# A change to a kernel

A Trainium2 kernel in raw Bass. Each change is traced through the code before it is run; then its result is given, and at the end why.

## The inputs

From the reference program:

~~~python
kernel_name = 'mk_adaln_d1_jaxref_r4_7e2388'
~~~

The reference program's inputs, by name, type and shape:

~~~text
L0_attn_query: float32 [4, 2048, 256]
L0_attn_Wq: float32 [256, 256]
L0_attn_Wk: float32 [256, 256]
L0_attn_Wv: float32 [256, 256]
L0_attn_Wo: float32 [256, 256]
L0_attn_lambda_q1: float32 [8]
L0_attn_lambda_k1: float32 [8]
L0_attn_lambda_q2: float32 [8]
L0_attn_lambda_k2: float32 [8]
L0_attn_subln_w: float32 [16]
L0_ffn_weight: float32 [256, 256]
L0_c: float32 [4, 256]
L0_wmod: float32 [256, 1536]
~~~

## The kernel

This version passes the check below. Parts that the changes do not touch are left out, as marked.

~~~python
from contextlib import ExitStack
import numpy as np
import concourse.bass as bass
from concourse import mybir
ALU = mybir.AluOpType
ACT = mybir.ActivationFunctionType
AX = mybir.AxisListType
# ... lines 8 to 20 stand in the diff
SQUARE_PAIR = float(np.array([SQUARE, SQUARE], np.float16).view(np.float32)[0])
def wait_alone(eng, sem, value, passed):
    eng.wait_ge(sem, value)
    eng.sem_inc(passed, 1)
class Chain:
    def __init__(self, eng, sem, start, passed=None):
        self.eng, self.sem, self.start, self.count, self.passed = eng, sem, start, 0, passed
    def then(self, instruction):
        self.count += 1
        instruction.then_inc(self.sem, 1)
        self.eng.wait_ge(self.sem, self.start + self.count)
        if self.passed:
            self.eng.sem_inc(self.passed, 1)
def adaln_diff_attention(nc, x, wqT, wkT, wvT, woT, lq1, lk1, lq2, lk2, subln, wfT, cT, wmod, out):
    B, T, E = x.shape
# ... lines 36 to 38 left out
    NS = 2 * NH
    NG = NS // 4
    CH = 512
# ... lines 42 to 44 left out
    EC = E // P
    HEADS = 4
    WIDE = 3
    RING = 2
    PRING = 7
# ... lines 50 to 60 left out
    BODY = 2 * UNITS
# ... lines 62 to 67 left out
    KS_ROWS = KQ + 1
    assert KS_ROWS <= 32
    FIRST_TILES = (2, 3, 0, 1)
    BOX = NC + 1
# ... lines 72 to 74 left out
    LAMBDA_INIT = float(0.8 - 0.6 * np.exp(-0.3 * 12))
    SCALING = float(np.float32(HD ** -0.5))
# ... lines 77 to 80 left out
    M_BLOCKS = 3
# ... lines 82 to 90 left out
    def part(p):
        return [p // 2 * NB + u for u in ((5, 6, 7, 8) if p % 2 else (0, 1, 2, 3))]
    A_TURN = [part(p) for p in range(7)] + [close(3 * NB + 7)]
    E_TURN = [close(3 * NB + 13), close(4 * NB + 3), part(10), close(5 * NB + 7), part(12), close(6 * NB + 14)]
# ... lines 95 to 101 left out
    def outputs(p):
        return [part(p), part(p + 1), part(p + 3), part(p + 4), part(p + 5), part(p + 6)]
    def steps_of(body):
        b, gp = body // GP, body % GP
        turn = gp == GP - 1 and b < B - 1
        at = {}
        def put(kind, job, tables):
            for i, units in enumerate(tables):
                for p, u in enumerate(units):
                    assert u not in at, (body, kind, i, u)
                    at[u] = (kind, job, i, p)
        if b < B - 1:
            put("a", body + NC, A_TURN if turn else [part(p) for p in (range(A_STEPS) if b else A_FIRST[body > 0])])
# ... lines 115 to 119 left out
        else:
            for tc, places in enumerate(E_LATE):
                for i, p in enumerate(places):
                    if p >= 4 * SEGS - 2:
                        if body == LAST and p in E_LAST:
                            put("e", b * NC + tc, [()] * i + [E_LAST[p]])
                    elif LATE + p // (2 * SEGS) == body:
                        put("e", b * NC + tc, [()] * i + [part(p % (2 * SEGS))])
        if turn:
            for i, u in enumerate(M_TURN):
                assert u not in at, (body, "m", i, u)
                at[u] = ("m", b + 1, i, PIECES - 1)
        return at
    S_LINKS, S_BOTH, E_LINKS = 4, 2, 2
# ... lines 134 to 140 stand in the diff
        if k in (0, ALL_SEGS - 1):
            return 0
        if turn and seg >= 3:
            return {3: 1, 5: 1, 7: 1}.get(seg, 0)
        light = {("a", 0): 1, ("a", 1): 1, ("a", 6): 2, ("a", 7): 2, ("e", 0): 2, ("e", 2): 1, ("e", 3): 1, ("e", 4): 2, ("e", 5): 2}
        steps = {step[0:3:2] for u, step in steps_of(k // SEGS).items() if u // NB == seg}
        normed = norm_at(k // SEGS) // NB == seg and k // SEGS + 1 < (B - 1) * GP
        return 2 if sum(light.get(step, 3) for step in steps) <= 5 and not normed else 1
    SHARED = [shared(k) for k in range(ALL_SEGS)]
    SHARES = [sum(SHARED[:k]) for k in range(ALL_SEGS + 1)]
    SEG_BANKS = NB * HEADS
    BATCH_BANKS = GP * SEGS * SEG_BANKS
    BATCH_SLOTS = -(-BATCH_BANKS // WIDE)
    BATCH_UNITS = GP * BODY
# ... lines 155 to 176 left out
    D_ORDER = {n: i for i, n in enumerate(D_BANKS)}
# ... lines 178 to 180 left out
    def key_order(k, j):
        units = [u for u in range(NB) if bank_id(k, u, j) not in D_ORDER]
        for at, places in zip(D_AT, d_places(k)):
            for u, head in places:
                if head == j:
                    units.insert(at, u)
# ... lines 187 to 197 left out
    def schedule():
        groups_at, steps_at, closed_at = [], [], {}
        g, queue, rest, closed, lead = 0, [], False, -APART, 0
        for s in range(ALL_SLOTS):
# ... lines 202 to 204 left out
            for n in slot_banks(s):
                if n % HEADS == HEADS - 1:
                    step = steps_of(n // HEADS // BODY).get(n // HEADS % BODY)
                    if step:
                        queue.append(step)
# ... lines 210 to 221 left out
                lead -= PIECE
                done.append(queue.pop(0))
                if done[-1][3] == PIECES - 1:
                    closed_at.setdefault(unit_of(s), []).append((s, *done[-1][0:3]))
                    closed = s
            lead = min(lead, LEAD_TWO if mixed else LEAD_THREE)
            groups_at.append(made)
            steps_at.append(done)
        return groups_at, steps_at, closed_at, g
    GROUPS_AT, STEPS_AT, CLOSED_AT, GROUPS_LEFT = schedule()
# ... lines 232 to 238 stand in the diff
    def evacuation(s, kind, i):
        return 815 if kind == "a" and i < 2 or kind == "e" and i in (2, 3) else 850 if kind == "m" else 700
    def first_slot(kind, job, i, start):
        return next((s for s in range(start, ALL_SLOTS) if any(step == (kind, job, i, 0) for step in STEPS_AT[s])), ALL_SLOTS)
    def order_of(b):
        order, later, clock, before = [], [], 0, b * BATCH_UNITS - 1
        def put(entry, cost):
            nonlocal clock
            order.append(entry)
            clock += cost
            if entry[0] == "sums" and (entry[1] % 2 or entry[1] == ALL_SEGS - 2):
                later.append((slot_of((entry[1] + 1) * SEG_BANKS) + 12, clock + 3300, 900, ("norms", entry[1])))
# ... lines 251 to 257 stand in the diff
                due = first_slot("e", entry[2], 2, entry[4])
                later.append((due - EARLY, 0, 2300, ("e_stats", entry[2])))
            elif entry[0] == "e_stats":
                due = first_slot("e", entry[1], 2, 0)
                later.append((due - 2, clock + 1300, 1400, ("e_apply", entry[1])))
            elif entry[0] == "a_stats":
                later.append((first_slot("a", entry[1], 0, 0), clock + 1300, 1400, ("a_apply", entry[1])))
        def fill(until, slot):
            while later:
                later.sort(key=lambda task: task[0])
                shares = [task for task in later if task[3][0] == "share"]
                heads = [task for task in later if task not in shares or task is shares[0]]
                ready = [task for task in heads if task[0] <= slot] or [task for task in heads if task[1] <= clock and clock + task[2] <= until + OVER]
                if not ready:
                    return
                later.remove(ready[0])
                put(ready[0][3], ready[0][2])
        if b:
            later.append((b * BATCH_SLOTS + 12, STARTS[b * BATCH_SLOTS] + 9000, 900, ("norms", b * GP * SEGS - 1)))
        clock = STARTS[b * BATCH_SLOTS]
        def flush_shares():
            for task in sorted((task for task in later if task[3][0] == "share"), key=lambda task: task[3]):
                later.remove(task)
                put(task[3], task[2])
        for s in range(b * BATCH_SLOTS, (b + 1) * BATCH_SLOTS):
# ... lines 283 to 285 left out
            if first:
# ... lines 287 to 289 left out
                if u == (8 if body == LATE - 2 else 2 * NB + 12) and (body % GP == 0 and b > 0 or body == LATE):
                    later.append((s + 10, 0, 1250, ("gates", b - 1 if body % GP == 0 else b)))
                if u == norm_at(body) and body + 1 < (B - 1) * GP:
                    later.append((s + 12, 0, 2300, ("a_stats", body + 1 + NC)))
# ... lines 294 to 305 left out
            at = start + 400 + (1000 if GROUPS_AT[s] else 0)
            for g in GROUPS_AT[s]:
                if g % NB == NB - 1 and g // NB % (GP * SEGS) < GP * SEGS - 1:
                    fill(at, s)
                    clock = max(clock, at)
                    put(("sums", g // NB), 3370 if g // NB % 2 else 2270)
            for p, step in enumerate(STEPS_AT[s]):
                if step[3] == PIECES - 1:
                    fill(at + 430 * (p + 1), s)
                    clock = max(clock, at + 430 * (p + 1))
                    put(("evacuate", *step[0:3], s), evacuation(s, step[0], step[2]))
# ... lines 317 to 346 left out
    k_scr = nc.dram_tensor("k_scr", [B, E, ROWS, T], F16, kind="Internal").ap()
    v_scr = nc.dram_tensor("v_scr", [B, NG, P, NB, 2 * VW], F32, kind="Internal").ap()
    m_scr = nc.dram_tensor("m_scr", [B, NS, T], F16, kind="Internal").ap()
    attn_scr = nc.dram_tensor("attn_scr", [B, E, T], F32, kind="Internal").ap()
    mod_scr = nc.dram_tensor("mod_scr", [B, 2, E], F32, kind="Internal").ap()
    with ExitStack() as ctx:
        def sb(name, shape, dt=F32):
            return ctx.enter_context(nc.sbuf_tensor(name, shape, dt))
        def sem(name):
            return ctx.enter_context(nc.semaphore(name))
        ident = sb("ident", [P, P])
# ... lines 358 to 363 stand in the diff
        c_exp = sb("c_exp", [P, EC, B])
        silu = sb("silu", [P, EC, B])
        cols_sb = sb("cols_sb", [P, 4, EC, B])
        gates = sb("gates", [P, 4, E])
        mod_sb, gate_abs, gate_sign = gates[0:B, 0:2, :], gates[0:B, 2, :], gates[0:B, 3, :]
        w_sum = sb("w_sum", [P, 1])
        w_scale = sb("w_scale", [P, 1])
        w_half = sb("w_half", [P, 2])
        w_low = sb("w_low", [P, EC, E])
        lam_in = sb("lam_in", [P, 4, HD])
# ... lines 374 to 382 left out
        probs = sb("probs", [P, PRING, WIDE, CH])
# ... lines 384 to 395 left out
        d_y = sb("d_y", [P, 2 * CH])
        d_n = gates[:, :, :].rearrange("p k e -> p (k e)")
# ... lines 398 to 428 left out
        m_flag = sb("m_flag", [1, 1], mybir.dt.int32)
# ... lines 430 to 438 left out
        p_parts = (a_parts, probs[:, :, :, :].rearrange("p s i c -> p (s i c)").bitcast(F16)[:, 0:4 * PARTS * CH].rearrange("p (i k t) -> p i k t", i=4, k=PARTS))
# ... lines 440 to 445 left out
        ps = ctx.enter_context(nc.psum_tensor("ps", [P, 8, 512], F32))
        pv = ps[:, 6, :]
        aux = ps[:, 7, :]
# ... lines 449 to 457 left out
            return (pv, aux)[h][:, h * Q:(h + 1) * Q]
        def score_bank(n):
            return slot_of(n) % RING * WIDE + place_in(n)
        def probs_of(n):
            if n in D_ORDER:
                block, half = divmod(D_ORDER[n] - 2 * SHARES[n // SEG_BANKS], 2)
                return d_probs[:, block, half, :]
            return probs[:, slot_of(n) % PRING, place_in(n), :]
        def exps_of(s):
            places = [place_in(n) for n in slot_banks(s) if n not in D_ORDER]
# ... lines 468 to 473 stand in the diff
        qkv_loaded = sem("qkv_loaded")
        out_loaded = sem("out_loaded")
        cols_product = sem("cols_product")
        cols_done = sem("cols_done")
        late_product = sem("late_product")
        p_turned = sem("p_turned")
        p_turned_read = sem("p_turned_read")
        p_projected = sem("p_projected")
        p_projected_read = sem("p_projected_read")
        p_bounded = sem("p_bounded")
# ... lines 484 to 546 left out
        exp_done = sem("exp_done")
# ... lines 548 to 560 left out
        d_read = sem("d_read")
        d_chain = sem("d_chain")
        d_done = sem("d_done")
        block = ctx.enter_context(nc.Block())
        @block.sync
        def _(sp):
# ... lines 567 to 626 left out
            def attention_store(body, segments):
                sp.wait_ge(seg_done, body * SEGS + segments[-1] + 1)
                for at in segments:
                    group, tc = group_of(body, at), place_of(body, at)[1]
                    for h in range(2):
                        rows, row = slice((group * 2 + h) * VD, (group * 2 + h + 1) * VD), (at % 2) * 64 + h * 32
# ... lines 633 to 640 left out
            def m_store(b, stored):
                for k in range(NC):
                    at = slice(k * CH, (k + 1) * CH)
                    sp.dma_start(m_scr[bass.ds(b, 1), :, at].rearrange("o h t -> (o h) t"), m_parts[:, at]).then_inc(stored, DMA)
# ... lines 645 to 784 left out
            def last_store(first, n, evacuated):
                sp.wait_ge(last_evacuated, evacuated)
                t = (NC - 1) * CH + first * P
                sp.dma_start(out[B - 1:B, t:t + n * P, :].rearrange("o (n p) e -> p (o n) e", p=P), e_x[:, first:first + n, :]).then_inc(last_stored, DMA)
            last_store(0, 2, 3)
            last_store(2, 1, 4)
            last_store(3, 1, 5)
            sp.wait_ge(e_stored, B * NC * DMA)
            sp.wait_ge(last_stored, 3 * DMA)
        @block.gpsimd
        def _(pool):
# ... lines 796 to 801 stand in the diff
            nc.gpsimd.affine_select(out=ident[:, :], in_=ident[:, :], compare_op=ALU.not_equal, fill=1.0, base=0,
                                    pattern=[[-1, P]], channel_multiplier=1).then_inc(ident_set, 1)
            pool.wait_ge(ident_set, 2)
            nc.gpsimd.tensor_copy(ident_h[:, :], ident[:, :]).then_inc(ident_set, 1)
            nc.gpsimd.memset(head_mask[:, :], 1.0).then_inc(ident_set, 1)
            pool.wait_ge(ident_set, 4)
            nc.gpsimd.affine_select(out=head_mask[:, :], in_=head_mask[:, :], compare_op=ALU.is_ge, fill=0.0, base=0,
                                    pattern=[[-HD, NS // EC]], channel_multiplier=1).then_inc(ident_set, 1)
            pool.wait_ge(ident_set, 5)
            nc.gpsimd.affine_select(out=head_mask[:, :], in_=head_mask[:, :], compare_op=ALU.is_ge, fill=0.0, base=HD - 1,
                                    pattern=[[HD, NS // EC]], channel_multiplier=-1).then_inc(ident_set, 1)
# ... lines 813 to 816 left out
            def a_split_parts(job, i):
                src = a_qk[:, i, :]
                link = Chain(pool, a_pool_chain, (job - NC) * 4 + i)
# ... lines 820 to 823 left out
                nc.gpsimd.tensor_tensor(a_parts[:, i, 1, :], src, a_parts[:, i, 0, :], ALU.subtract).then_inc(a_split, 1)
# ... lines 825 to 836 left out
            def low(tc, p):
                i = FIRST_TILES[p]
                pool.wait_ge(p_head, tc * 4 + p + 1)
                nc.gpsimd.tensor_tensor(first_parts(tc, i)[:, 1, :], a_qk[:, i, :], first_parts(tc, i)[:, 0, :], ALU.subtract).then_inc(a_split, 1)
# ... lines 841 to 848 left out
            for b in range(B):
                if b == B - 1:
                    pool.wait_ge(m_evacuated, B * M_STEPS)
                    for tile in keys[2:]:
                        nc.gpsimd.memset(tile.bitcast(F32), SQUARE_PAIR).then_inc(late_cleared, 1)
                held, shares = [], SHARES[b * GP * SEGS]
                for what, *task in order_of(b):
                    if what == "a_stats":
                        a_power(task[0])
                    elif what == "e_stats":
                        e_power(task[0])
                    elif what == "sums" and (task[0] % 2 and task[0] < ALL_SEGS - 1 or task[0] == ALL_SEGS - 2):
                        rows = slice(0, P if task[0] % 2 else 64)
                        pool.wait_ge(seg_ms_done, task[0] // 2 + 1)
                        nc.gpsimd.tensor_tensor(seg_rs[rows, :], seg_ms[rows, :], neg_half[rows, :], ALU.pow).then_inc(seg_rs_done, 1)
                    elif what == "evacuate" and task[0] == "a" and 2 <= task[2] < 6:
                        held.append(task)
                    elif what == "share" and task[1] == 6:
                        shares = task[0] + 1
                    if shares == SHARES[min(ALL_SEGS, unit_of(held[0][3]) // NB + 1)] if held else False:
                        if shares:
                            pool.wait_ge(d_done, shares)
                        for kind, job, i, slot in held:
                            a_split_parts(job, i - 2)
                        held = []
                for kind, job, i, slot in held:
                    a_split_parts(job, i - 2)
            for h in range(2):
                pool.wait_ge(seg_ms_done, SEG_PAIRS + 1 + h)
                c = slice(h * (Q // 32), (h + 1) * (Q // 32))
                nc.gpsimd.tensor_tensor(seg_rs[0:64, c], seg_ms[0:64, c], neg_half[0:64, c], ALU.pow).then_inc(seg_rs_done, 1)
            for h in range(2):
# ... lines 881 to 883 left out
        def _(act):
# ... lines 885 to 887 left out
            nc.scalar.activation(c_exp[:, :, :], c_sb[:, :, :], ACT.Exp, scale=-1.0).then_inc(c_exp_done, 1)
            def turned(tc):
                if tc == 0:
                    act.wait_ge(cols_done, 1)
                for i in range(EC):
                    act.wait_ge(p_turned, tc * EC + i + 1)
                    nc.scalar.activation(p_hT[tc % 2][:, i, :], ps[:, i, :], ACT.Identity, bias=cols_sb[:, 0, i, 0:1], scale=cols_sb[:, 1, i, 0:1]).then_inc(p_turned_read, 1)
            def projected(tc, p):
# ... lines 896 to 900 left out
                if i < 2:
                    nc.scalar.activation(a_qk[:, i, :], ps[:, 2 + i, :], ACT.Copy, scale=SCALING * UNIT).then_inc(p_projected_read, 1)
                else:
                    nc.scalar.activation(a_qk[:, i, :], ps[:, 2 + i, :], ACT.Copy, scale=UNIT, accum_out=a_sum[:, i - 2, tc:tc + 1]).then_inc(p_projected_read, 1)
# ... lines 905 to 908 left out
            def valued(tc):
# ... lines 910 to 913 left out
                for j in range(2):
                    act.wait_ge(p_valued, tc * 2 + j + 1)
                    for n in range(2):
                        last = nc.scalar.activation(a_v[:, :, 2 * j + n, :, 0:VD], ps[:, 6 + j, n * E:(n + 1) * E].rearrange("p (g h d) -> p g h d", g=NG, h=2), ACT.Copy)
                    last.then_inc(p_valued_read, 1)
            turned(0)
            for tc in range(NC):
                for p in range(4):
                    projected(tc, p)
                if tc < NC - 1:
                    turned(tc + 1)
                valued(tc)
            act.wait_ge(lam_sum_done, 1)
            nc.scalar.activation(lam_exp[:, :], lam_sum[:, :], ACT.Exp).then_inc(lam_exp_done, 1)
            nc.scalar.activation(act_open[:, :], lam_sum[:, :], ACT.Exp).then_inc(exp_done, RING)
            for k in range(NC):
# ... lines 930 to 941 stand in the diff
                    nc.scalar.activation(e_hT[:, c, h * Q:(h + 1) * Q], ps[:, LAST_TURN + c, h * Q:(h + 1) * Q], ACT.Identity,
                                         bias=cols_sb[:, 2, c, B - 1:B], scale=cols_sb[:, 3, c, B - 1:B]).then_inc(last_turned_read, 1)
        @block.tensor
        def _(pe):
            def columns(kinds, bank):
                for n, kind in enumerate(kinds):
                    for i in range(EC):
                        for c in range(EC):
                            last = nc.tensor.matmul(bank[:, (n * EC + i) * B:(n * EC + i + 1) * B], wmod_sb[:, c, kind * E + i * P:kind * E + (i + 1) * P], silu[:, c, :],
                                                    start=(c == 0), stop=(c == EC - 1))
# ... lines 952 to 954 left out
            columns((0, 1), ps[:, 7, :]).then_inc(cols_product, 1)
# ... lines 956 to 965 left out
            def feature_product(w, f, hT, half, c, bank):
                t = slice(half * (CH // 2), (half + 1) * (CH // 2))
# ... lines 968 to 987 left out
            def m_step(m, i, bank=aux):
                if i == 0:
                    pe.wait_ge(m_open, m + 1)
                if i < M_BOUNDS:
                    for blk in range(M_BLOCKS * i, min(M_BLOCKS * (i + 1), NB)):
                        for c in range(EC):
                            at = (blk % M_BLOCKS) * (NS * BOX) + c * (NS // EC) * BOX
                            for sign in range(2):
                                last = nc.tensor.matmul(bank[:, at:at + (NS // EC) * BOX], q_sign[:, c, sign, blk * P:(blk + 1) * P],
# ... lines 997 to 1016 left out
            def scores(s):
# ... lines 1018 to 1020 left out
                pe.wait_ge(exp_done, s + 1)
                if s >= RING and reads_below(s - RING):
                    pe.wait_ge(d_read, reads_below(s - RING))
                for n in slot_banks(s):
                    k, u, j = n // SEG_BANKS, n % SEG_BANKS // HEADS, n % HEADS
                    buf, tc = place_of(k // SEGS, k % SEGS)
                    at = slice(32 * j, 32 * j + KS_ROWS)
                    if k == ALL_SEGS - 1:
                        h = u // (NB // 2)
                        for pair in range(2):
                            blk = u % (NB // 2) * 2 + pair
                            last = nc.tensor.matmul(ps[:, score_bank(n), pair * Q:(pair + 1) * Q], keys[buf][at, blk * P:(blk + 1) * P],
                                                    queries[buf][at, tc * CH + h * Q:tc * CH + (h + 1) * Q], start=True, stop=True)
                    else:
                        last = nc.tensor.matmul(ps[:, score_bank(n), :], keys[buf][at, u * P:(u + 1) * P], queries[buf][at, tc * CH:(tc + 1) * CH], start=True, stop=True)
                last.then_inc(scores_ready, 1)
            def weighted(g):
# ... lines 1038 to 1041 left out
                pe.wait_ge(exp_done, RING + NEEDS[g] + 1)
                shares = [SHARES[k] + (D_ORDER[n] - 2 * SHARES[k]) // 2 + 1 for n in banks if n in D_ORDER]
                if shares:
                    pe.wait_ge(d_done, max(shares))
# ... lines 1046 to 1061 left out
            def turn(tc):
                pe.wait_ge(a_normed, tc + 1)
                for i in range(EC):
                    if tc > 0:
                        pe.wait_ge(p_turned_read, (tc - 1) * EC + i + 1)
                    for p in range(PIECES):
                        last = a_piece(i, p, ps[:, i, :])
# ... lines 1069 to 1071 left out
            for tc in range(NC):
                pe.wait_ge(p_turned_read, (tc + 1) * EC)
                for j, i in enumerate(FIRST_TILES):
                    if tc > 0:
                        pe.wait_ge(p_projected_read, (tc - 1) * 4 + j + 1)
                    for p in range(PIECES):
                        last = a_piece(2 + i, p, ps[:, 2 + i, :], p_hT[tc % 2])
# ... lines 1079 to 1081 left out
                for j in range(2):
                    if tc > 0:
                        pe.wait_ge(p_valued_read, (tc - 1) * 2 + j + 1)
                    for p in range(PIECES):
                        last = a_piece(6 + j, p, ps[:, 6 + j, :], p_hT[tc % 2])
                    last.then_inc(p_valued, 1)
            for i in range(NC):
                m_step(0, i, ps[:, FIRST_BANKS[i], :])
            m_step(0, CRIT + 1, ps[:, 0, :])
# ... lines 1091 to 1094 left out
            columns((3, 4), ps[:, 6, :])
            for i in range(NC, M_BOUNDS):
                pe.wait_ge(p_bounded, NC * 4)
                m_step(0, i, ps[:, FIRST_BANKS[i], :])
            skip_hint = pe.mark_branch_hint_location()
            nc.tensor.matmul(ps[:, 6, 2 * EC * B:2 * EC * B + 1], ones[:, :], w_sum[:, :], start=True, stop=True)
            def gate_rows(n, kind):
                for c in range(EC):
                    last = nc.tensor.matmul(ps[0:B, 7, n * E:(n + 1) * E], silu[:, c, :], wmod_sb[:, c, kind * E:(kind + 1) * E], start=(c == 0), stop=(c == EC - 1))
                return last
            gate_rows(0, 2)
            m_step(0, CRIT, ps[:, FIRST_BANKS[CRIT], :])
            gate_rows(1, 5).then_inc(late_product, 1)
            for k in range(1, NC):
                m_step(0, CRIT + 1 + k, ps[:, k, :])
# ... lines 1110 to 1115 left out
            for b in range(B):
# ... lines 1117 to 1122 left out
                with nc.body(f"pe_exact_{b}", valid_engines=[pe.engine]):
# ... lines 1124 to 1129 left out
                    with pe.Fori(0, NG) as g:
                        pe.wait_ge(m_rows_loaded, (runs * EXACT_LOADS + (g + 1) * ROW_LOADS) * DMA)
                        for n in range(4 * NB):
                            head, blk = n // NB, n % NB
                            at = 32 * head
                            pe.wait_ge(m_reduced, (runs * NG + g) * (4 * NB) + n + 1)
                            for k in range(NC):
                                last = nc.tensor.matmul(ps[:, 4 * (n % 2) + k, :], queries[0][at:at + KQ, blk * P:(blk + 1) * P],
                                                        keys[0][at:at + KQ, k * CH:(k + 1) * CH], start=True, stop=True)
# ... lines 1139 to 1194 left out
            def last_products(hT, w, h, c):
                for n in (2 * h, 2 * h + 1):
                    for j in range(0, P, 32):
                        last = nc.tensor.matmul(ps[j:j + 32, LAST_BANKS[n], 0:E], hT[:, c, n * P + j:n * P + j + 32], w[:, c, :], start=(c == 0), stop=(c == EC - 1))
                    yield last
            def last_turns(h):
                pe.wait_ge(e_normed, FINAL + 1 + h)
                for c in range(EC):
                    for n in (2 * h, 2 * h + 1):
                        last = transposed(normed, c, n, ps[:, LAST_TURN + c, :])
# ... lines 1205 to 1231 left out
        def _(dve):
            V = nc.vector
            def norm_stats(link, src, ve, var_sem):
# ... lines 1235 to 1240 left out
                V.tensor_scalar(ve[:, :], moments[:, :, 1], EPS, None, ALU.add).then_inc(var_sem, 1)
            def norm_apply(src, rstd, rstd_sem, job, done):
                dve.wait_ge(rstd_sem, job + 1)
                for n in range(BPC):
                    last = V.tensor_scalar(normed[:, n, :], src[:, n, :], moments[:, n, 0:1], rstd[:, n:n + 1], ALU.subtract, ALU.mult)
                last.then_inc(done, 1)
            def a_stats(job):
# ... lines 1248 to 1251 left out
                norm_stats(Chain(dve, a_chain, job * 2), p_x[job % 2] if job < NC else a_x, a_ve, a_var)
            def a_apply(job):
                norm_apply(p_x[job % 2] if job < NC else a_x, a_rstd, a_rstd_done, job, a_normed)
            link = Chain(dve, start_chain, 0)
            dve.wait_ge(c_exp_done, 1)
            link.then(V.tensor_scalar(c_exp[:, :, :], c_exp[:, :, :], 1.0, None, ALU.add))
            link.then(V.reciprocal(c_exp[:, :, :], c_exp[:, :, :]))
            V.tensor_tensor(silu[:, :, :], c_sb[:, :, :], c_exp[:, :, :], ALU.mult).then_inc(silu_done, 1)
# ... lines 1260 to 1270 left out
            def columns(first, bank):
                two = bank[:, 0:2 * EC * B].rearrange("p (k i b) -> p k i b", k=2, i=EC)
                V.tensor_copy(cols_sb[:, first, :, :], two[:, 0, :, :])
                V.tensor_scalar(cols_sb[:, first + 1, :, :], two[:, 1, :, :], 1.0, None, ALU.add).then_inc(cols_done, 1)
            dve.wait_ge(cols_product, 1)
            columns(0, ps[:, 7, :])
            def bounds(i, tc):
                src, at, c = a_qk[:, i, :], slice(tc, tc + 1), i % 2
                if i < 2:
                    for sign, op in enumerate((ALU.max, ALU.min)):
                        V.tensor_scalar(q_sign[:, c, sign, tc * CH:(tc + 1) * CH], src, 0.0, None, op)
                    return V.tensor_reduce(a_qabs[:, c, at], src, axis=AX.X, op=ALU.max, apply_absolute_value=True)
                V.tensor_reduce(box[:, c, 0, at], src, axis=AX.X, op=ALU.max)
                return V.tensor_reduce(box[:, c, 1, at], src, axis=AX.X, op=ALU.min)
# ... lines 1285 to 1287 left out
            def a_bounds(job, i):
# ... lines 1289 to 1291 left out
                if i >= 2:
                    last = V.tensor_reduce(a_sum[:, i - 2, tc:tc + 1], a_qk[:, i, :], axis=AX.X, op=ALU.add)
                last.then_inc(a_bounded, 1)
                dve.wait_ge(a_bounded, (job - NC) * 4 + i + 1)
            def a_evacuate(job, i, m, tc, bank=aux):
# ... lines 1297 to 1301 left out
                if i < 2:
                    last = V.tensor_scalar(a_hT[:, i, :], bank, cols_sb[:, 1, i, m:m + 1], cols_sb[:, 0, i, m:m + 1], ALU.mult, ALU.add)
                elif i < 6:
                    last = V.tensor_scalar(a_qk[:, i - 2, :], bank, SCALING * UNIT if i < 4 else UNIT, None, ALU.mult)
# ... lines 1306 to 1309 left out
            def e_evacuate(job, i, bank=aux):
# ... lines 1311 to 1317 left out
                if i in (2, 3):
                    V.tensor_scalar(e_hT[:, i - 2, :], bank, cols_sb[:, 3, i - 2, b:b + 1], cols_sb[:, 2, i - 2, b:b + 1], ALU.mult, ALU.add).then_inc(e_evacuated, 1)
                    return
                base, dst = (e_x, e_x2) if i < 2 else (e_x2, e_y)
                V.tensor_tensor(dst[:, n0:n0 + 2, :], two, base[:, n0:n0 + 2, :], ALU.add).then_inc(e_evacuated, 1)
                dve.wait_ge(e_evacuated, job * E_STEPS + i + 1)
            def gate_weights(b):
                if b == 0:
                    dve.wait_ge(subln_loaded, NH // 2 * DMA)
                    V.tensor_scalar(subln_sb[:, :], subln_sb[:, :], 1.0 - LAMBDA_INIT, None, ALU.mult).then_inc(subln_scaled, 1)
                    dve.wait_ge(subln_scaled, 1)
                dve.wait_ge(e_mod_loaded, (b + 1) * 2 * EC * DMA)
                V.scalar_tensor_tensor(wo_gated[:, :, :], wo[:, :, :], subln_sb[:, 0:1], wo_gated[:, :, :], ALU.mult, ALU.mult)
                V.tensor_tensor(wf_gated[:, :, :], wf[:, :, :], wf_gated[:, :, :], ALU.mult).then_inc(e_gated, 1)
            def e_stats(job):
                norm_stats(Chain(dve, e_chain, job * E_LINKS), e_x2, e_ve, e_var)
            def e_apply(job):
                norm_apply(e_x2, e_rstd, e_rstd_done, job, e_normed)
            d_blocks = [d_probs[:, r, :, :].rearrange("p h c -> p (h c)") for r in range(2)]
            def block_y(j):
                return d_blocks[1] if j else d_y[:, :]
# ... lines 1339 to 1364 stand in the diff
                c, columns = slice(h * (Q // 32), (h + 1) * (Q // 32)), slice(h * Q, (h + 1) * Q)
                link = Chain(dve, s_chain, SEG_PAIRS * (2 * S_LINKS + S_BOTH) - S_LINKS + h * (S_LINKS + S_BOTH))
                dve.wait_ge(pv_done, OPEN + (ALL_SEGS - 1) * NB + (h + 1) * (NB // 2))
                V.transpose(seg_t[:, c, :].rearrange("p c d -> p (c d)"), half_bank(h)).then_inc(pv_read, 1)
                dve.wait_ge(pv_read, ALL_SEGS + 1 + h)
                link.then(V.reciprocal(seg_r[:, c], seg_t[:, c, VD]))
                link.then(V.scalar_tensor_tensor(seg_w[:, c, :], seg_t[:, c, 0:VD], coef[:, 0:1],
                                                 seg_r[:, c].rearrange("p (c o) -> p c o", o=1).broadcast_to([P, Q // 32, VD]), ALU.mult, ALU.mult))
                link.then(V.tensor_copy(seg_w2[0:64, c, :], seg_w[64:128, c, :]))
                link.then(V.tensor_tensor(seg_d[0:64, c, :], seg_w[0:64, c, :], seg_w2[0:64, c, :], ALU.add))
                link.then(V.tensor_tensor(seg_sq[0:64, c, :], seg_d[0:64, c, :], seg_d[0:64, c, :], ALU.mult))
                link.then(V.tensor_reduce(seg_ss[0:64, c], seg_sq[0:64, c, :], axis=AX.X, op=ALU.add))
                V.tensor_scalar(seg_ms[0:64, c], seg_ss[0:64, c], 1.0 / VD, EPS, ALU.mult, ALU.add).then_inc(seg_ms_done, 1)
            def last_norms(h):
                c = slice(h * (Q // 32), (h + 1) * (Q // 32))
                dve.wait_ge(seg_rs_done, SEG_PAIRS + 1 + h)
                for v in range(2):
                    q = slice(32 * v, 32 * v + 32)
                    last = V.tensor_tensor(seg_a[:, c, v * VD:(v + 1) * VD], seg_d[q, c, :],
                                           seg_rs[q, c].rearrange("p (c o) -> p c o", o=1).broadcast_to([32, Q // 32, VD]), ALU.mult)
# ... lines 1385 to 1389 left out
            def last_evacuate(h, product, src, dst, each):
                for n in ((2 * h, 2 * h + 1) if each else (2 * h,)):
                    many = 1 if each else 2
                    dve.wait_ge(last_product, product + n % 2)
                    V.tensor_tensor(dst[:, n:n + many, :], ps[:, LAST_BANKS[n]:LAST_BANKS[n] + many, 0:E], src[:, n:n + many, :], ALU.add).then_inc(last_evacuated, 1)
            def last_stats(h):
                link, blocks = Chain(dve, e_chain, (FINAL + h) * E_LINKS), (2 * h, 2 * h + 1)
# ... lines 1397 to 1402 left out
                V.tensor_scalar(e_ve[:, 2 * h:2 * h + 2], moments[:, 2 * h:2 * h + 2, 1], EPS, None, ALU.add).then_inc(e_var, 1)
            def last_apply(h):
                dve.wait_ge(e_rstd_done, FINAL + 1 + h)
                for n in (2 * h, 2 * h + 1):
                    last = V.tensor_scalar(normed[:, n, :], a_x[:, n, :], moments[:, n, 0:1], e_rstd[:, n:n + 1], ALU.subtract, ALU.mult)
                last.then_inc(e_normed, 1)
            def segment_sums(body, s):
                k = body * SEGS + s
                second, links = k % 2, 2 * S_LINKS + S_BOTH
                link = Chain(dve, s_chain, k // 2 * links + second * S_LINKS)
# ... lines 1413 to 1416 left out
                link.then(V.scalar_tensor_tensor(seg_w[:, :, :], seg_t[:, :, 0:VD], coef[:, 0:1],
                                                 seg_r[:, :].rearrange("p (c o) -> p c o", o=1).broadcast_to([P, NQ, VD]), ALU.mult, ALU.mult))
                here, other = slice(64 * second, 64 * second + 64), slice(64 - 64 * second, 128 - 64 * second)
                link.then(V.tensor_copy(seg_w2[here, :, :], seg_w[other, :, :]))
                link.then(V.tensor_tensor(seg_d[here, :, :], seg_w[here, :, :], seg_w2[here, :, :], ALU.add))
                if second or k == ALL_SEGS - 2:
                    rows = slice(0, P if second else 64)
                    link.then(V.tensor_tensor(seg_sq[rows, :, :], seg_d[rows, :, :], seg_d[rows, :, :], ALU.mult))
                    link.then(V.tensor_reduce(seg_ss[rows, :], seg_sq[rows, :, :], axis=AX.X, op=ALU.add))
                    V.tensor_scalar(seg_ms[rows, :], seg_ss[rows, :], 1.0 / VD, EPS, ALU.mult, ALU.add).then_inc(seg_ms_done, 1)
            def segment_norms(body, s):
# ... lines 1428 to 1430 left out
                V.tensor_tensor(seg_n[rows, :, :, :].rearrange("p m q d -> p q m d"), seg_d[rows, :, :].rearrange("p (q m) d -> p q m d", q=2),
                                seg_rs[rows, :].rearrange("p (q m o) -> p q m o", q=2, o=1).broadcast_to([rows.stop, 2, NQ // 2, VD]), ALU.mult).then_inc(s_chain_n, 1)
# ... lines 1433 to 1436 left out
            def m_means(m):
                link = Chain(dve, m_chain, m * M_LINKS)
                link.then(V.tensor_reduce(m_mean[:, :], a_sum[:, :, :], axis=AX.X, op=ALU.add))
                for sign in range(2):
                    last = V.tensor_scalar(box[:, :, sign, NC], m_mean[:, :], 1.0 / T, None, ALU.mult)
                link.then(last)
                for c in range(EC):
                    for sign in range(2):
                        last = V.tensor_tensor(box_w[:, c, sign, :, :], head_mask[:, :].rearrange("p (h o) -> p h o", o=1).broadcast_to([P, HH, BOX]),
                                               box[:, c, sign:sign + 1, :].broadcast_to([P, HH, BOX]), ALU.mult)
                last.then_inc(m_open, 1)
                return link
            def m_sizes(link):
# ... lines 1450 to 1453 left out
                link.then(V.scalar_tensor_tensor(m_size[:, 0, :], m_size[:, 3, :], MAX_SLACK / MAX_SIZE, m_size[:, 2, :], ALU.mult, ALU.mult))
                link.then(V.tensor_reduce(m_crit[:, 1:2], m_size[:, 0, :], axis=AX.X, op=ALU.max))
            def m_evacuate(link, m, i, bank=aux):
                dve.wait_ge(m_product, m * M_STEPS + (i if m else FIRST_MADE.index(i)) + 1)
                if i < M_BOUNDS:
# ... lines 1459 to 1462 left out
                    V.tensor_tensor(m_slack[:, first * NS:over * NS], cols, bound[:, :, NC], ALU.subtract).then_inc(m_evacuated, 1)
# ... lines 1464 to 1468 left out
                elif i == CRIT:
                    V.tensor_reduce(m_worst[:, :], bank[0:1, 0:P], axis=AX.X, op=ALU.max).then_inc(m_evacuated, 1)
                    dve.wait_ge(m_evacuated, m * M_STEPS + CRIT + 1)
                    V.tensor_scalar(m_flag[:, :], m_worst[:, :], MAX_SLACK * SQUARE, None, ALU.is_gt).then_inc(m_flag_set, 1)
# ... lines 1473 to 1475 left out
            def maxima_split(done, blks=slice(0, NB)):
                V.tensor_scalar(m_split[:, blks, :], m_cols[:, blks, :], -1.0 / SQUARE, HEADROOM, ALU.mult, ALU.add).then_inc(done, 1)
            for tc in range(NC):
# ... lines 1479 to 1490 left out
                if tc == NC - 1:
                    for i in range(2):
                        m_evacuate(mlink, 0, i, ps[:, FIRST_BANKS[i], :])
# ... lines 1494 to 1496 left out
                if tc == 1:
                    dve.wait_ge(out_loaded, 2 * DMA)
                    V.tensor_reduce(w_sum[:, :], wf[:, :, :], axis=AX.XY, op=ALU.add, apply_absolute_value=True).then_inc(w_sum_done, 1)
                    dve.wait_ge(small_loaded, 4 * DMA)
                    lam4 = lam_in[:, :, :].rearrange("p (i j) d -> p i j d", j=2)
                    link.then(V.tensor_tensor(lam_prod[:, :, :], lam4[:, :, 0, :], lam4[:, :, 1, :], ALU.mult))
                    V.tensor_reduce(lam_sum[:, :], lam_prod[:, :, :], axis=AX.X, op=ALU.add).then_inc(lam_sum_done, 1)
            dve.wait_ge(p_bounded, NC * 4)
            m_sizes(mlink)
            for i in range(2, CRIT + 1):
                m_evacuate(mlink, 0, i, ps[:, FIRST_BANKS[i], :])
            assert mlink.count == M_LINKS, mlink.count
            dve.wait_ge(late_product, 1)
            link.then(V.tensor_scalar(w_scale[:, :], ps[:, 6, 2 * EC * B:2 * EC * B + 1], 1.0 / (E * E), 1e-5, ALU.mult, ALU.max))
            columns(2, ps[:, 6, :])
            V.tensor_copy(mod_sb[:, :, :].rearrange("b k e -> b (k e)"), ps[0:B, 7, :])
            V.memset(m_mean[:, :], 0.0).then_inc(m_evacuated, NC)
            dve.wait_ge(lam_exp_done, 1)
            link.then(V.tensor_scalar(coef[:, :], lam_exp[:, 1:2], lam_exp[:, 0:1], -LAMBDA_INIT, ALU.subtract, ALU.add))
# ... lines 1516 to 1519 left out
            for kind in range(2):
                link.then(V.scalar_tensor_tensor(gate_abs[:, :], mod_sb[:, kind, :], -1.0, mod_sb[:, kind, :], ALU.mult, ALU.max))
                V.tensor_scalar(gate_abs[:, :], gate_abs[:, :], 0.25, None, ALU.max)
                link.then(V.tensor_scalar(gate_sign[:, :], mod_sb[:, kind, :], 0.0, 2.0, ALU.is_ge, ALU.mult))
                link.then(V.scalar_tensor_tensor(mod_sb[:, kind, :], gate_sign[:, :], -1.0, gate_abs[:, :], ALU.add, ALU.mult))
            V.tensor_copy(e_open_t[0:B, :], mod_sb[:, 0, 0:1]).then_inc(mod_done, 1)
            V.tensor_scalar(w_half[:, 0:1], w_scale[:, :], 0.5, None, ALU.mult)
            link.then(V.tensor_scalar(w_half[:, 1:2], w_scale[:, :], -0.5, None, ALU.mult))
            V.tensor_scalar(w_low[:, :, :], wf[:, :, :], w_half[:, 1:2], w_scale[:, :], ALU.is_lt, ALU.mult)
            link.then(V.tensor_scalar(wf[:, :, :], wf[:, :, :], w_half[:, 0:1], w_scale[:, :], ALU.is_gt, ALU.mult))
            link.then(V.tensor_tensor(wf[:, :, :], wf[:, :, :], w_low[:, :, :], ALU.subtract))
# ... lines 1531 to 1534 left out
            for b in range(B):
                dve.wait_ge(m_flag_set, b + 1)
                exact = dve.value_load(m_flag[0:1, 0:1], min_val=0, max_val=1)
                with dve.If(exact > 0):
                    runs = dve.snap(exact_runs, min_val=0, max_val=B - 1)
                    with dve.Fori(0, NG) as g:
                        for n in range(4 * NB):
                            head, blk = n // NB, n % NB
                            wait_alone(dve, m_scores, (runs * NG + g) * (4 * NB) + n + 1, dve_passed)
                            V.tensor_reduce(m_cols[:, blk, bass.ds(g * 4 + head, 1)], ps[:, 4 * (n % 2):4 * (n % 2) + 4, :], axis=AX.XY, op=ALU.max).then_inc(m_reduced, 1)
# ... lines 1545 to 1554 left out
                for what, *task in order_of(b):
                    if what == "read":
                        share_read(task[0])
                    elif what == "share":
                        share_part(*task)
                    elif what == "sums":
                        segment_sums(task[0] // SEGS, task[0] % SEGS)
                    elif what == "norms":
                        segment_norms(task[0] // SEGS, task[0] % SEGS)
                    elif what == "evacuate":
                        kind, job, i, slot = task
# ... lines 1566 to 1573 left out
                    elif what == "bounds":
                        a_bounds(*task)
                    elif what == "e_stats":
                        e_stats(task[0])
                    elif what == "e_apply":
                        e_apply(task[0])
                    elif what == "a_stats":
                        a_stats(task[0])
                    elif what == "a_apply":
                        a_apply(task[0])
                    elif what == "gates":
                        gate_weights(task[0])
                    elif what == "means":
                        link = m_means(task[0])
                        m_sizes(link)
                    elif what == "last_sums":
                        last_sums(0)
                    elif what == "last_norms":
# ... lines 1592 to 1605 left out
_OUTS = [((4, 2048, 256), "float32")]
def kernel(**inputs):
# ... lines 1608 to 1610 left out
    plain = {k: np.asarray(v) for k, v in inputs.items()}
# ... lines 1612 to 1620 left out
    for name, a in laid:
        a = np.ascontiguousarray(a)
        arrays[f"in_{name}_dram"] = a
        args.append(nc.dram_tensor(f"in_{name}_dram", a.shape, mybir.dt.from_np(a.dtype), kind="ExternalInput").ap())
    for i, (shape, dtype) in enumerate(_OUTS):
        args.append(nc.dram_tensor(f"out_{i}_dram", shape, mybir.dt.from_np(np.dtype(dtype)), kind="ExternalOutput").ap())
# ... lines 1627 to 1629 left out
~~~

## The check

Each version is built for the chip and then run in the instruction-level simulator with its race detector on. The run must end, and the outputs must be finite and agree with the reference within bounds. A version can fail by a data race, a semaphore race, a deadlock, NaN or inf, wrong values, a read of memory that it has not written, or a refusal by the build. The simulator fills memory that was never written with NaN and refuses most reads of bytes that still belong to an earlier tile. The race detector takes semaphore waits and drains, with what follows from them, as order. Queue order serves between TensorE's matmuls and transposes, except in the row-tile case below; on another engine it does not order a compute instruction's write after an earlier compute instruction's read, whatever the distance. It also counts as data races, when nothing orders them, two engines on one PSUM bank and 32-partition quadrant, reads included; two matmuls from different row tiles of one tiling mode into one bank and quadrant; and two Pool instructions in which different Q7 cores both read or both write the same 16 partitions, the cores being counted from each operand's start partition. A wait on an engine's compute instruction covers its earlier compute instructions. Most reads of SBUF or PSUM bytes last written under another tensor's name are refused, padding included.

## Change 1, to the kernel above

~~~diff
--- before.py
+++ after.py
@@ -8,13 +8,14 @@
 F32 = mybir.dt.float32
 BF16 = mybir.dt.bfloat16
 F16 = mybir.dt.float16
+I32 = mybir.dt.int32
 P = 128
-POLY = [-2.135305643081665, 4.020981311798096, 4.626499652862549, -0.9490653276443481]
-SHIFT = 1.2185084819793701
-LEAD = 1.3595123291015625
-BIAS = (126.0 + LEAD) / 4.0 - 64.0
-ROUND = 1.5 * 2.0 ** 21
-QUARTER_LOG2E = float(np.log2(np.e) / 4.0)
+POLY = [-0.9341297723814943, 2.4233820625103575, 5.176821583615651, 1.7852414559499343]
+POLY_SCALE = 0.2812099198503226
+EIGHT = float(np.log(8.0))
+WHOLE_BITS, PART_BITS, PART_SIGN = 0x7F800000, 0x007FFFFF, -0x41800000
+WHOLE_FLIP = 0x40000000 | int(np.float32(POLY_SCALE).view(np.int32)) & PART_BITS
+LOG2E_BITS = float(np.log2(np.e) * 2.0 ** 23)
 EXP_LOW = -87.0
 UNIT = 8.0
 SQUARE = UNIT * UNIT
@@ -134,7 +135,7 @@
     SEG_PAIRS = ALL_SEGS // 2
     D_UNITS = ((4, 6), (8, 10))
     D_AT = (14, 15)
-    D_LINKS = 6
+    D_LINKS = 5
     def shared(k):
         b, gp, seg = k // (GP * SEGS), k // SEGS % GP, k % SEGS
         turn = gp == GP - 1 and b < B - 1
@@ -232,7 +233,7 @@
     GROUP_SLOT = {g: s for s, made in enumerate(GROUPS_AT) for g in made}
     def groups_behind(b):
         return [g for made in GROUPS_AT[b * BATCH_SLOTS:(b + 1) * BATCH_SLOTS] for g in made if g < b * (GP * SEGS * NB)]
-    SHARE_COST = (695, 1230, 695, 1225, 1225, 1225, 1225)
+    SHARE_COST = (695, 695, 1225, 1225, 1225, 1225)
     STARTS = [0]
     for s in range(ALL_SLOTS):
         STARTS.append(STARTS[-1] + (TWO if any(n in D_ORDER for n in slot_banks(s)) else THREE))
@@ -251,7 +252,7 @@
             elif entry[0] == "read" and D_ORDER[entry[1]] % 2:
                 share = D_ORDER[entry[1]] // 2
                 due = GROUP_SLOT.get(next(g for g in range(entry[1] // SEG_BANKS * NB, ALL_SEGS * NB) if entry[1] in group_banks(g)), ALL_SLOTS)
-                later.extend((due, 0, SHARE_COST[part], ("share", share, part)) for part in range(7))
+                later.extend((due, 0, SHARE_COST[part], ("share", share, part)) for part in range(6))
             elif entry[0] == "evacuate" and entry[1] == "a" and 2 <= entry[3] < 6:
                 later.append((ALL_SLOTS, 0, 1400 if entry[3] < 4 else 2040, ("bounds", entry[2], entry[3] - 2)))
             elif entry[0] == "evacuate" and entry[1] == "e" and entry[3] == 1:
@@ -358,6 +359,7 @@
         ident_h = sb("ident_h", [P, P], F16)
         ones = sb("ones", [P, P])
         neg_half = sb("neg_half", [P, 16])
+        eight = sb("eight", [P, 1])
         wq, wk, wv, wo, wf = (sb(f"w_{n}", [P, EC, E]) for n in ("q", "k", "v", "o", "f"))
         wmod_sb = sb("wmod_sb", [P, EC, 6 * E])
         c_sb = sb("c_sb", [P, EC, B])
@@ -468,6 +470,7 @@
             return slice(places[0], places[-1] + 1, 2 if places == [0, 2] else 1)
         sp_passed, pool_passed, pe_passed, dve_passed = (sem(f"{e}_passed") for e in ("sp", "pool", "pe", "dve"))
         consts_set = sem("consts_set")
+        eight_set = sem("eight_set")
         c_loaded = sem("c_loaded")
         wmod_rest_loaded = sem("wmod_rest_loaded")
         small_loaded = sem("small_loaded")
@@ -796,6 +799,7 @@
             def clear(tile, word):
                 nc.gpsimd.memset(tile[:, :].bitcast(F32), word).then_inc(consts_set, 1)
             nc.gpsimd.memset(neg_half[:, :], -0.5).then_inc(consts_set, 1)
+            nc.gpsimd.memset(eight[:, :], EIGHT).then_inc(eight_set, 1)
             clear(keys[0], SQUARE_PAIR)
             nc.gpsimd.memset(ident[:, :], 0.0).then_inc(ident_set, 1)
             pool.wait_ge(ident_set, 1)
@@ -930,12 +934,13 @@
                 act.wait_ge(m_product, FIRST_MADE.index(CRIT + 1 + k) + 1)
                 nc.scalar.activation(m_parts[:, k * CH:(k + 1) * CH], ps[0:NS, k, :], ACT.Copy).then_inc(p_maxima, 1)
             act.wait_ge(p_stored[1], (4 + 2) * (len(ROW_RUNS) * DMA))
+            act.wait_ge(eight_set, 1)
             for s in range(ALL_SLOTS):
                 act.wait_ge(scores_ready, s + 1)
                 if s >= PRING:
                     act.wait_ge(pv_done, OPEN + LAST_USE[s - PRING] + 1)
                 at, base = exps_of(s), s % RING * WIDE
-                nc.scalar.activation(probs[:, s % PRING, at, :], ps[:, base + at.start:base + at.stop:at.step, :], ACT.Exp, scale=1.0 / SQUARE).then_inc(exp_done, 1)
+                nc.scalar.activation(probs[:, s % PRING, at, :], ps[:, base + at.start:base + at.stop:at.step, :], ACT.Exp, bias=eight[:, 0:1], scale=1.0 / SQUARE).then_inc(exp_done, 1)
             for h in range(2):
                 for c in range(EC):
                     act.wait_ge(last_turned, h * EC + c + 1)
@@ -1339,26 +1344,24 @@
             def share_read(n):
                 j, half = divmod(D_ORDER[n] - 2 * SHARES[n // SEG_BANKS], 2)
                 dve.wait_ge(scores_ready, slot_of(n) + 1)
-                V.tensor_scalar(block_y(j)[:, half * CH:(half + 1) * CH], ps[:, score_bank(n), :], EXP_LOW * SQUARE, QUARTER_LOG2E / SQUARE, ALU.max, ALU.mult).then_inc(d_read, 1)
+                V.tensor_scalar(block_y(j)[:, half * CH:(half + 1) * CH].bitcast(I32), ps[:, score_bank(n), :], EXP_LOW * SQUARE, LOG2E_BITS / SQUARE, ALU.max, ALU.mult).then_inc(d_read, 1)
             def share_part(share, part):
                 k = D_BANKS[2 * share] // SEG_BANKS
                 j = share - SHARES[k]
-                link, y, out = Chain(dve, d_chain, share * D_LINKS + part), block_y(j), d_blocks[j]
+                link, y, out = Chain(dve, d_chain, share * D_LINKS + part), block_y(j).bitcast(I32), d_blocks[j]
                 if part == 0:
                     dve.wait_ge(d_read, 2 * (share + 1))
-                    link.then(V.tensor_scalar(d_n, y, ROUND, -ROUND, ALU.add, ALU.add))
+                    link.then(V.tensor_scalar(d_n.bitcast(I32), y, WHOLE_BITS, WHOLE_FLIP, ALU.bitwise_and, ALU.bitwise_xor))
                 elif part == 1:
-                    link.then(V.scalar_tensor_tensor(d_y[:, :], d_n, SHIFT, y, ALU.subtract, ALU.subtract))
+                    link.then(V.tensor_scalar(d_y[:, :].bitcast(I32), y, PART_BITS, PART_SIGN, ALU.bitwise_and, ALU.bitwise_or))
                 elif part == 2:
-                    link.then(V.tensor_scalar(d_n.bitcast(mybir.dt.int32), d_n, BIAS, 2.0 ** 25, ALU.add, ALU.mult))
+                    link.then(V.scalar_tensor_tensor(d_y[:, :], d_y[:, :], POLY[0], d_y[:, :], ALU.add, ALU.mult))
                 elif part == 3:
-                    link.then(V.scalar_tensor_tensor(out, d_y[:, :], -POLY[0], d_y[:, :], ALU.add, ALU.mult))
+                    link.then(V.scalar_tensor_tensor(out, d_y[:, :], POLY[1], d_y[:, :], ALU.add, ALU.mult))
                 elif part == 4:
-                    link.then(V.scalar_tensor_tensor(out, out, POLY[1], out, ALU.add, ALU.mult))
-                elif part == 5:
                     link.then(V.scalar_tensor_tensor(out, out, POLY[2], d_y[:, :], ALU.add, ALU.mult))
                 else:
-                    V.scalar_tensor_tensor(out, out, -POLY[3], d_n, ALU.add, ALU.mult).then_inc(d_done, 1)
+                    V.scalar_tensor_tensor(out, out, POLY[3], d_n, ALU.add, ALU.mult).then_inc(d_done, 1)
                     dve.wait_ge(d_done, share + 1)
             NQ = CH // 32
             def last_sums(h):
~~~

### Trace

1. The hunks in order.
 - Constants: new POLY, POLY_SCALE, EIGHT, bit masks, LOG2E_BITS and I32. SHIFT, LEAD, BIAS, ROUND and QUARTER_LOG2E go.
 - D_LINKS goes from 6 to 5 (counts on `d_chain`).
 - SHARE_COST goes from seven entries to six.
 - `later.extend` makes parts `range(6)` instead of `range(7)`.
 - New SBUF tensor `eight` [P,1] and new semaphore `eight_set`.
 - Pool memsets `eight`.
 - ScalarE waits on `eight_set`, and the Exp takes `bias=eight[:, 0:1]`.
 - `share_read` writes int32 into `block_y`.
 - `share_part` has six parts over `d_y`, `d_n` and `d_probs`, the last one incrementing `d_done`.

2. Is the bit arithmetic right? `share_read` gives y = x·log2(e)·2^23 as int32. At x = -87 that is about -125.5·2^23, inside int32. Bits 30..23 hold floor n modulo 256. Xor with 0x40000000 adds 128, so the exponent field is n+128, and at n = -126 it is 2, still a normal number. The mantissa of 0.28121 is 1.12484, so d_n = 1.12484·2^(n+1) = 8·0.28121·2^n. The factor 8 matches the ScalarE bias log 8.

3. Is the polynomial right? PART_SIGN = -0x41800000 is the pattern 0xBE800000, so t = -(1+f)/4. Part 2 makes u = (t - 0.93413)·t.
 - f = 0: t = -0.25, u = 0.29603, (u + 2.42338)·u = 0.80503, then (… + 5.17682)·u = 1.77082, plus 1.78524 = 3.55606, times 0.28121 = 1.0000.
 - f = 0.5: u = 0.49092, end 5.02903, times 0.28121 = 1.4142.
 - f → 1: u = 0.71707, end 7.1121, giving 2.0000.
 The values fit 2^f at the ends and the middle.

4. Are the operands legal? The bitwise operations read int32 views and write int32 views in SBUF. The Trainium skill (VectorE scalar operands and raw-bit mode) states that in bit-vector mode the streams pass raw bits and an immediate is a raw 32-bit pattern, so the masks act as bits. All four integers fit signed 32 bits. The PSUM source of `share_read` stays fp32 and its destination is SBUF. How the builder encodes a Python integer immediate is not printed.

5. Who writes `eight` before ScalarE reads it? `nc.gpsimd.memset(eight[:, :], EIGHT).then_inc(eight_set, 1)` writes all P rows under that name. `act.wait_ge(eight_set, 1)` stands before the slot loop. One increment and one wait target: closed. `consts_set` keeps its count because the memset uses its own semaphore.

6. Does the chain count agree? Parts 0 to 4 use `link.then`, five increments per share, with start `share * 5 + part`. Share 0 waits for 1, 2, 3, 4, 5; share 1 begins at 5 and part 0 waits for 6. Part 5 increments `d_done` once and waits `share + 1`. In-place part 1 for j = 0 reads and writes `d_y` after part 0 has been waited for, and j = 1 reads `d_blocks[1]` until part 1, before part 3 overwrites it. VectorE's counts hold.

7. Who else uses a part number? Pool walks the same `order_of(b)`: `elif what == "share" and task[1] == 6: shares = task[0] + 1`. No hunk touches this line. Entries are `("share", share, part)` with part from `range(6)`, so `task[1]` runs 0 to 5. The last part used to be 6 and is now 5. The branch is never taken.

8. What does `shares` govern? It starts per batch as `SHARES[b * GP * SEGS]`, which is 0 for b = 0. Each `evacuate` of kind "a" with step 2 to 5 is appended to `held`. It is released only when `shares == SHARES[min(ALL_SEGS, unit_of(held[0][3]) // NB + 1)]`. `shared(k)` returns 0 for k = 0, the last segment and some late segments of a turn body; otherwise at least 1. So SHARES[1] = 0, SHARES[2] ≥ 1 and the sum never falls.
 - First trip: a first held evacuation in segment 0 could still be released, since 0 == SHARES[1].
 - Middle trip: a first held one in segment 1 or later of body 0 needs at least 1 against a `shares` stuck at 0, so it stays.
 - Later batch: segment b·GP·SEGS itself has a share, so even the first comparison fails.
 The a_split calls wait until `for kind, job, i, slot in held` after the whole `order_of(b)`.

9. Is late splitting harmful? `a_split_parts(job, i - 2)` reads `a_qk[:, i, :]`, and `a_evacuate` for the next job writes that same `a_qk[:, i - 2, :]`. Each body with b < B - 1 puts job body + NC, so a batch with several bodies holds several jobs on that single buffer. VectorE must therefore be kept from overwriting `a_qk` until Pool's `a_split` of the previous job. The lines that would carry that wait in `a_evacuate` are left out.

10. With such a wait, follow the two queues. VectorE stops at the next job's step 2, needing the previous job's `a_split`. Pool, still inside the loop over `order_of(0)`, goes on to `pool.wait_ge(seg_ms_done, task[0] // 2 + 1)` for a segment whose `segment_sums` stands after that evacuation in VectorE's order, or to `a_power` of a later `a_stats`. That value comes only from VectorE, and the held splits stand behind it in Pool's order. Neither moves. Any consumer of `a_split` inside the batch, such as the store of the parts, stalls likewise.

11. Without such a wait, VectorE would overwrite `a_qk` with nothing ordering it against Pool's later reads: a data race and wrong keys. The earlier version was accepted with release at the share's last part, which fits a guarded buffer, so the waiting case is the likelier.

12. Weighing. The numerics, the bias, the chain counts and the new tensor close. The stale `task[1] == 6` on Pool is certain on every schedule: held splits move to the end of the batch while VectorE's next evacuation into `a_qk` depends on them. The forecast is a deadlock in the first batch, with a data race on `a_qk` as the lesser possibility.

Verdict before the run: it deadlocks (chance of passing: 4 in 100).

### Result

The version deadlocked.

~~~text
DeadlockException: Deadlock detected!
simulate(): machine quiescent with 52 timeline(s) still parked — deadlock:
  core 0 I-12916: parked on SemWait { wait: SyncWait { sync_type: semaphore, id: 207, ant_name: Some("d_read"), wait_mode: sem_ge_imm, wait_value: Some(23), wait_reg: None }, receive_overhead_ns: 29 }
  core 0 I-1671: parked on SemWait { wait: SyncWait { sync_type: semaphore, id: 149, ant_name: Some("a_var"), wait_mode: sem_ge_imm, wait_value: Some(6), wait_reg: None }, receive_overhead_ns: 35 }
[cut]
~~~

## Trying a fix

Step 7 found it: the stale `task[1] == 6`. The message fits step 10's branch with Pool at `a_power` of a later `a_stats`: `a_var` at 6 is likely Pool in `a_power(5)`, ahead of held splits. `d_read` at 23 is odd, so it is TensorE's wait in `scores`, not VectorE's `2 * (share + 1)`. Pool must recognise part 5.

~~~diff
--- before.py
+++ after.py
@@ -868,5 +868,5 @@
                     elif what == "evacuate" and task[0] == "a" and 2 <= task[2] < 6:
                         held.append(task)
-                    elif what == "share" and task[1] == 6:
+                    elif what == "share" and task[1] == 5:
                         shares = task[0] + 1
                     if shares == SHARES[min(ALL_SEGS, unit_of(held[0][3]) // NB + 1)] if held else False:
~~~

Part 5 is now the last part of a share and the one that increments `d_done`, so `shares` advances again and Pool releases each held split at the place in its order where the earlier version did. The `d_done` target still counts shares. The remaining risk is a fault the deadlock hid: the new exponent arithmetic, the bounds on the output, or a task order moved by the shorter share. The hand-checked numerics weigh towards a pass. Chance of passing: 85 in 100.

The patched version passed the check.

The pass confirms that Pool's test was the fault and that no second one hid behind it in the simulator; the patched version was not run on a chip. The patch cures the fault and gives up no part of the change. Testing against `len(SHARE_COST) - 1` would mend the same line. That `a_power(5)` was the parked call remains a guess at left-out lines.

## Why change 1 failed

The number that Pool tests must be a part that `order_of` emits; the last part is the one that increments `d_done`, for which Pool then waits. The rule comes from the code: the tested entry alone advances `shares`, with which the release of the held splits is compared. Before the change, `range(7)` ended at the part Pool tested. A chip would likely hang too: the Trainium skill's page on debugging hangs names unsatisfiable semaphore waits as a cause. Not run there.

The trace in hindsight. Steps 7 and 8 decided it. Step 10 is false in "VectorE stops at the next job's step 2": with `a_var` short of 6, `a_stats(5)` was not done, so VectorE stood before any evacuation of job 5. Step 10's other branch, Pool at "`a_power` of a later `a_stats`", fits the message. Whether VectorE's next evacuation into `a_qk` depends on the held splits, as step 12 says, rests on the same left-out waits, and the message does not show it. Steps 9 to 11 rested on left-out waits, as step 9 said. The runs leave open which wait held VectorE; the race of step 11 was not reported. The patched version's pass supports the arithmetic of steps 2 and 3 and the integer masks that step 4 left open, in the simulator only.

To carry over. When a change renumbers the parts of a task list that several engines walk, check every engine's comparison with a part number, above all the one that marks the last part and releases held work.
